# Rescheduling the final 1x1 projection (w2) of each strip, with its residual add and its store

A Trainium2 kernel in raw Bass, reviewed for correctness before it was run.

## The reference

~~~python
import numpy as np
import jax
import jax.numpy as jnp
def _softmax(x, axis=-1):
    return jax.nn.softmax(x, axis=axis)
def _gelu(x):
    return jax.nn.gelu(x, approximate=True)
def _silu(x):
    return jax.nn.silu(x)
def _sigmoid(x):
    return jax.nn.sigmoid(x)
def _layernorm(x, axis=-1, eps=1e-5):
    m = jnp.mean(x, axis=axis, keepdims=True)
    v = jnp.var(x, axis=axis, keepdims=True)
    return (x - m) / jnp.sqrt(v + eps)
def _scatter_add(tgt, idx, src, axis=0):
    return tgt.at[idx].add(src)
def _segment_sum(src, seg, n):
    return jax.ops.segment_sum(src, seg, n)
kernel_name = 'mk_conv_seq_d2_conv_nchw96_d1e003'
def setup_inputs(seed: int = 0):
    np.random.seed(seed)
    _w = jnp.asarray
    def _rec_inputs():
        import jax
        import jax.numpy as jnp
        _gk = jax.random.key(seed)
        x = -0.0001538 + 1 * jax.random.normal(jax.random.fold_in(_gk, 1), (16, 96, 64, 64), jnp.float32)
        return x
    x = _rec_inputs()
    def _L0_conv_setup():
        import jax, jax.numpy as jnp
        import numpy as np
        WS = 8
        K = 9
        BN_EPS = 1e-05
        def conv1x1(x, w, b):
            return jnp.einsum('bchw,oc->bohw', x, w) + b[None, :, None, None]
        def affine(x, s, t):
            return x * s[None, :, None, None] + t[None, :, None, None]
        def window_partition(x, ws):
            B, C, H, W = x.shape
            x = x.reshape(B, C, H // ws, ws, W // ws, ws)
            x = x.transpose(0, 2, 4, 1, 3, 5)
            return x.reshape(-1, C, ws, ws)
        def window_reverse(win, ws, B, H, W):
            C = win.shape[1]
            x = win.reshape(B, H // ws, W // ws, C, ws, ws)
            x = x.transpose(0, 3, 1, 4, 2, 5)
            return x.reshape(B, C, H, W)
        def knn_idx(nodes, k):
            nrm = jnp.maximum(jnp.linalg.norm(nodes, axis=-1, keepdims=True), 1e-12)
            xn = nodes / nrm
            sq = jnp.sum(xn * xn, axis=-1, keepdims=True)
            dist = sq - 2.0 * jnp.einsum('bnc,bmc->bnm', xn, xn) + sq.transpose(0, 2, 1)
            _, idx = jax.lax.top_k(-dist, k)
            return idx
        key = jax.random.key(seed)
        ks = jax.random.split(key, 16)
        B, C, H, W = (16, 96, 64, 64)
        O = 2 * C
        def bn(k1, k2, n):
            g = 1.0 + 0.1 * jax.random.normal(k1, (n,), jnp.float32)
            b = 0.1 * jax.random.normal(k2, (n,), jnp.float32)
            return (g, b)
        x = jax.random.normal(ks[0], (B, C, H, W), jnp.float32)
        fc1_w = 0.05 * jax.random.normal(ks[1], (C, C), jnp.float32)
        fc1_b = 0.02 * jax.random.normal(ks[2], (C,), jnp.float32)
        fc1_s, fc1_t = bn(ks[3], ks[4], C)
        ew = 0.05 * jax.random.normal(ks[5], (O, 2 * C), jnp.float32)
        eb = 0.02 * jax.random.normal(ks[6], (O,), jnp.float32)
        es, et = bn(ks[7], ks[8], O)
        fc2_w = 0.05 * jax.random.normal(ks[9], (C, O), jnp.float32)
        fc2_b = 0.02 * jax.random.normal(ks[10], (C,), jnp.float32)
        fc2_s, fc2_t = bn(ks[11], ks[12], C)
        return {'x': x, 'fc1_w': fc1_w, 'fc1_b': fc1_b, 'fc1_s': fc1_s, 'fc1_t': fc1_t, 'ew': ew, 'eb': eb, 'es': es, 'et': et, 'fc2_w': fc2_w, 'fc2_b': fc2_b, 'fc2_s': fc2_s, 'fc2_t': fc2_t}
    _L0_conv_all = _L0_conv_setup()
    _L0_conv_in = {k: v for k, v in _L0_conv_all.items() if k in ('fc1_w', 'fc1_b', 'fc1_s', 'fc1_t', 'ew', 'eb', 'es', 'et', 'fc2_w', 'fc2_b', 'fc2_s', 'fc2_t', )}
    del _L0_conv_all
    def _L1_conv_setup():
        import jax, jax.numpy as jnp
        import numpy as np
        B, C, H, W = (64, 96, 56, 56)
        HID, OUP = (576, 96)
        EPS = 1e-05
        def _bn(x, g, b, m, v):
            scale = (g * jax.lax.rsqrt(v + EPS)).reshape(1, -1, 1, 1)
            shift = (b - m * g * jax.lax.rsqrt(v + EPS)).reshape(1, -1, 1, 1)
            return x * scale + shift
        key = jax.random.key(seed)
        ks = jax.random.split(key, 16)
        n = lambda k, s, sc=1.0: jax.random.normal(k, s, dtype=jnp.float32) * sc
        u = lambda k, s: jax.random.uniform(k, s, dtype=jnp.float32, minval=0.5, maxval=1.5)
        return {'x': n(ks[0], (B, C, H, W)), 'w1': n(ks[1], (HID, C), 0.05), 'g1': u(ks[2], (HID,)), 'b1': n(ks[3], (HID,), 0.1), 'm1': n(ks[4], (HID,), 0.1), 'v1': u(ks[5], (HID,)), 'wd': n(ks[6], (HID, 1, 3, 3), 0.05), 'gd': u(ks[7], (HID,)), 'bd': n(ks[8], (HID,), 0.1), 'md': n(ks[9], (HID,), 0.1), 'vd': u(ks[10], (HID,)), 'w2': n(ks[11], (OUP, HID), 0.05), 'g2': u(ks[12], (OUP,)), 'b2': n(ks[13], (OUP,), 0.1), 'm2': n(ks[14], (OUP,), 0.1), 'v2': u(ks[15], (OUP,))}
    _L1_conv_all = _L1_conv_setup()
    _L1_conv_in = {k: v for k, v in _L1_conv_all.items() if k in ('w1', 'g1', 'b1', 'm1', 'v1', 'wd', 'gd', 'bd', 'md', 'vd', 'w2', 'g2', 'b2', 'm2', 'v2', )}
    del _L1_conv_all
    return {
        "x": x,
        "L0_conv_fc1_w": _L0_conv_in["fc1_w"],
        "L0_conv_fc1_b": _L0_conv_in["fc1_b"],
        "L0_conv_fc1_s": _L0_conv_in["fc1_s"],
        "L0_conv_fc1_t": _L0_conv_in["fc1_t"],
        "L0_conv_ew": _L0_conv_in["ew"],
        "L0_conv_eb": _L0_conv_in["eb"],
        "L0_conv_es": _L0_conv_in["es"],
        "L0_conv_et": _L0_conv_in["et"],
        "L0_conv_fc2_w": _L0_conv_in["fc2_w"],
        "L0_conv_fc2_b": _L0_conv_in["fc2_b"],
        "L0_conv_fc2_s": _L0_conv_in["fc2_s"],
        "L0_conv_fc2_t": _L0_conv_in["fc2_t"],
        "L1_conv_w1": _L1_conv_in["w1"],
        "L1_conv_g1": _L1_conv_in["g1"],
        "L1_conv_b1": _L1_conv_in["b1"],
        "L1_conv_m1": _L1_conv_in["m1"],
        "L1_conv_v1": _L1_conv_in["v1"],
        "L1_conv_wd": _L1_conv_in["wd"],
        "L1_conv_gd": _L1_conv_in["gd"],
        "L1_conv_bd": _L1_conv_in["bd"],
        "L1_conv_md": _L1_conv_in["md"],
        "L1_conv_vd": _L1_conv_in["vd"],
        "L1_conv_w2": _L1_conv_in["w2"],
        "L1_conv_g2": _L1_conv_in["g2"],
        "L1_conv_b2": _L1_conv_in["b2"],
        "L1_conv_m2": _L1_conv_in["m2"],
        "L1_conv_v2": _L1_conv_in["v2"],
    }
def reference(x, L0_conv_fc1_w, L0_conv_fc1_b, L0_conv_fc1_s, L0_conv_fc1_t, L0_conv_ew, L0_conv_eb, L0_conv_es, L0_conv_et, L0_conv_fc2_w, L0_conv_fc2_b, L0_conv_fc2_s, L0_conv_fc2_t, L1_conv_w1, L1_conv_g1, L1_conv_b1, L1_conv_m1, L1_conv_v1, L1_conv_wd, L1_conv_gd, L1_conv_bd, L1_conv_md, L1_conv_vd, L1_conv_w2, L1_conv_g2, L1_conv_b2, L1_conv_m2, L1_conv_v2):
    import jax
    import jax.numpy as jnp
    def _L0_conv_ref(x, fc1_w, fc1_b, fc1_s, fc1_t, ew, eb, es, et, fc2_w, fc2_b, fc2_s, fc2_t):
        import jax, jax.numpy as jnp
        import numpy as np
        WS = 8
        K = 9
        BN_EPS = 1e-05
        def conv1x1(x, w, b):
            return jnp.einsum('bchw,oc->bohw', x, w) + b[None, :, None, None]
        def affine(x, s, t):
            return x * s[None, :, None, None] + t[None, :, None, None]
        def window_partition(x, ws):
            B, C, H, W = x.shape
            x = x.reshape(B, C, H // ws, ws, W // ws, ws)
            x = x.transpose(0, 2, 4, 1, 3, 5)
            return x.reshape(-1, C, ws, ws)
        def window_reverse(win, ws, B, H, W):
            C = win.shape[1]
            x = win.reshape(B, H // ws, W // ws, C, ws, ws)
            x = x.transpose(0, 3, 1, 4, 2, 5)
            return x.reshape(B, C, H, W)
        def knn_idx(nodes, k):
            nrm = jnp.maximum(jnp.linalg.norm(nodes, axis=-1, keepdims=True), 1e-12)
            xn = nodes / nrm
            sq = jnp.sum(xn * xn, axis=-1, keepdims=True)
            dist = sq - 2.0 * jnp.einsum('bnc,bmc->bnm', xn, xn) + sq.transpose(0, 2, 1)
            _, idx = jax.lax.top_k(-dist, k)
            return idx
        B, C, H, W = x.shape
        tmp = x
        y = affine(conv1x1(x, fc1_w, fc1_b), fc1_s, fc1_t)
        win = window_partition(y, WS)
        Bw = win.shape[0]
        nodes = win.reshape(Bw, C, WS * WS).transpose(0, 2, 1)
        idx = jax.lax.stop_gradient(knn_idx(nodes, K))
        x_j = jax.vmap(lambda n, i: n[i])(nodes, idx)
        x_i = nodes[:, :, None, :]
        feat = jnp.concatenate([jnp.broadcast_to(x_i, x_j.shape), x_j - x_i], axis=-1)
        h = jnp.einsum('bnkc,oc->bnko', feat, ew) + eb
        h = h * es + et
        h = jax.nn.gelu(h, approximate=False)
        h = jnp.max(h, axis=2)
        O = h.shape[-1]
        win_out = h.transpose(0, 2, 1).reshape(Bw, O, WS, WS)
        y = window_reverse(win_out, WS, B, H, W)
        y = affine(conv1x1(y, fc2_w, fc2_b), fc2_s, fc2_t)
        return y + tmp
    def _L1_conv_ref(x, w1, g1, b1, m1, v1, wd, gd, bd, md, vd, w2, g2, b2, m2, v2):
        import jax, jax.numpy as jnp
        import numpy as np
        B, C, H, W = (64, 96, 56, 56)
        HID, OUP = (576, 96)
        EPS = 1e-05
        def _bn(x, g, b, m, v):
            scale = (g * jax.lax.rsqrt(v + EPS)).reshape(1, -1, 1, 1)
            shift = (b - m * g * jax.lax.rsqrt(v + EPS)).reshape(1, -1, 1, 1)
            return x * scale + shift
        h = jnp.einsum('oc,bchw->bohw', w1, x)
        h = jax.nn.relu(_bn(h, g1, b1, m1, v1))
        h = jax.lax.conv_general_dilated(h, wd, window_strides=(1, 1), padding=((1, 1), (1, 1)), feature_group_count=HID, dimension_numbers=('NCHW', 'OIHW', 'NCHW'))
        h = jax.nn.relu(_bn(h, gd, bd, md, vd))
        h = jnp.einsum('oc,bchw->bohw', w2, h)
        h = _bn(h, g2, b2, m2, v2)
        return x + h
    def _gn(v, G=32, eps=1e-5):
        B_, C_, H_, W_ = v.shape
        g = v.reshape(B_, G, C_ // G, H_, W_)
        m = jnp.mean(g, axis=(2, 3, 4), keepdims=True)
        s = jnp.var(g, axis=(2, 3, 4), keepdims=True)
        return ((g - m) / jnp.sqrt(s + eps)).reshape(v.shape)
    def _ln_c(v, eps=1e-6):
        m = jnp.mean(v, axis=1, keepdims=True)
        s = jnp.var(v, axis=1, keepdims=True)
        return (v - m) / jnp.sqrt(s + eps)
    def _ln_t(v, eps=1e-5):
        m = jnp.mean(v, axis=-1, keepdims=True)
        s = jnp.var(v, axis=-1, keepdims=True)
        return (v - m) / jnp.sqrt(s + eps)
    def _to_tokens(v):
        B_, C_, H_, W_ = v.shape
        return v.reshape(B_, C_, H_ * W_).transpose(0, 2, 1)
    def _from_tokens(t, like):
        B_, C_, H_, W_ = like.shape
        return t.transpose(0, 2, 1).reshape(B_, C_, H_, W_)
    x = _L0_conv_ref(x, L0_conv_fc1_w, L0_conv_fc1_b, L0_conv_fc1_s, L0_conv_fc1_t, L0_conv_ew, L0_conv_eb, L0_conv_es, L0_conv_et, L0_conv_fc2_w, L0_conv_fc2_b, L0_conv_fc2_s, L0_conv_fc2_t)
    x = _L1_conv_ref(x, L1_conv_w1, L1_conv_g1, L1_conv_b1, L1_conv_m1, L1_conv_v1, L1_conv_wd, L1_conv_gd, L1_conv_bd, L1_conv_md, L1_conv_vd, L1_conv_w2, L1_conv_g2, L1_conv_b2, L1_conv_m2, L1_conv_v2)
    return x
_drawn_inputs = setup_inputs
def setup_inputs(seed=0):
    import zlib
    import numpy as np
    out = dict(_drawn_inputs(seed))
    spreads = {}
    factors = {'L0_conv_fc1_b': 3.745,
     'L0_conv_eb': 5.294,
     'L0_conv_fc2_b': 2.845,
     'L1_conv_g1': 47.345,
     'L1_conv_b1': 20.315,
     'L1_conv_m1': 6.809,
     'L1_conv_v1': 152.198,
     'L1_conv_vd': 67.564,
     'L1_conv_gd': 2.932}
    for name, (base, spread) in spreads.items():
        noise = np.random.default_rng([zlib.crc32(name.encode()), seed]).standard_normal(out[name].shape)
        drawn = base * np.exp(spread * noise) if base else spread * noise
        out[name] = jnp.asarray(drawn.astype(out[name].dtype))
    for name, factor in factors.items():
        out[name] = (out[name] * factor).astype(out[name].dtype)
    return out
~~~

## The kernel before

This version passed the check below.

Parts that the change does not touch are left out, as marked.

~~~python
import concourse.bass as bass
from concourse import mybir
from contextlib import ExitStack
B, C, H, W = 16, 96, 64, 64
WS = 8
NODES = WS * WS
O = 2 * C
KN = 8
HID = 576
FULL, HALF = HID // 128, HID % 128
PAIRS = (H // WS) * (W // WS) // 2
CHUNKS = H // WS
PPC = PAIRS // CHUNKS
CW = WS * W
STRIP = 16
STRIPS = H // STRIP
SLOTS = PAIRS // STRIPS
TAPS = 9
MISC = 3
PADW = W + 2
ONE128 = 128
NPAIRS, NSTRIPS = B * PAIRS, B * STRIPS
def valid(v, n):
    return not isinstance(v, int) or 0 <= v < n
FC1_AT = {5: (0, 7), 6: (1, 0), 13: (1, 1), 14: (1, 2), 21: (1, 3), 22: (1, 4), 29: (1, 5), 30: (1, 6)}
SSQ_AT = {2: (0, 5), 3: (0, 6), 6: (0, 7), 10: (1, 0), 18: (1, 1), 19: (1, 2), 22: (1, 3), 26: (1, 4)}
FC1_FIRST = {16: (1, 0), 17: (1, 1), 18: (1, 2), 19: (1, 3), 22: (1, 4), 29: (1, 5), 30: (1, 6)}
SSQ_FIRST = {18: (1, 0), 19: (1, 1), 21: (1, 2), 22: (1, 3), 26: (1, 4)}
ROOTS_AT = 22
NORMS_AT = 7
INV_AT = {8: 0}
ROWS_AT = 9
XN_AT = {11: 0, 12: 1, 13: 2, 14: 3}
W1_AT = {-1: [(0, 0), (0, 1), (0, 2)], 0: [(1, 0)], 1: [(1, 1), (1, 2)], 2: [(2, 0), (2, 1), (2, 2)],
         3: [(3, 0), (3, 1), (3, 2)], 4: [(4, 0), (4, 2)]}
KEEP_AT = {-2: (0, 1), 2: (2, 3)}
UPPER_AT, LOWER_AT = {2: FULL}, {5: FULL}
TAP0_AT = {}
TAP0_LATE = {0: [0], 1: [1], 3: [2], 4: [3], 5: [4]}
RELU2_AT = {6: [0], 7: [1], 10: [2, 4], 11: [3]}
W2_AT = {12: 0, 14: 1, 15: 2, 16: 3}
TAP_COUNTS = [3, 4, 4, 4, 5, 5, 5, 4, 2]
PRODUCT_AT = {0: 0, 1: 1, 6: 2, 7: 3}
SUM_AT = {5: (0,), 6: (1,), 9: (2,), 10: (3,)}
SELF_AT = {2: 'self_half', 3: 'self_full', 4: 'self_half', 5: 'self_full'}
ORDER = ('ssq', 'fc1', 'inv', 'self_full', 'self_half', 'fc2', 'w1', 'w2')
ADD_AT = {o + 1: q for o, q in W2_AT.items() if q % 2 == 1}
STORE_AT = {o + 2: q for o, q in W2_AT.items() if q % 2 == 1}
FIRST = [(g, k) for k in range(1, TAPS - 1) for g in (0, 1)]
SECOND = [(2, 1), (3, 1), (2, 2), (3, 2), (4, 1), (2, 3), (3, 3), (4, 2), (2, 4), (4, 3), (3, 4), (2, 5), (4, 4), (3, 5),
          (2, 6), (4, 5), (3, 6), (2, 7), (4, 6), (3, 7), (4, 7), (4, 8)]
TAP_AT = {2 + n: (FIRST + SECOND)[sum(TAP_COUNTS[:n]):sum(TAP_COUNTS[:n + 1])]
          for n in range(len(TAP_COUNTS))}
def w1_slot(gr, m):
    return next(o for o, parts in W1_AT.items() if (gr, m) in parts)
def w1_last(t, gr):
    return (gr, 2 if t == 0 else 1 if gr < FULL else 0)
def due_in(table, b, p):
    found = []
    for o in sorted(table, reverse=True):
        if (p - o) % SLOTS == 0:
            k = (p - o) // SLOTS - 2
            if valid(STRIPS * b + k, NSTRIPS):
                found.append((o, k % STRIPS, STRIPS * b + k, table[o]))
    return found
def misc_jobs(b, p):
    jobs = []
    half = p // 16
    bi = b + half
    c0 = 4 if half == 0 else 0
    q = p % 16
    first = isinstance(b, int) and b < 0
    for kind, table in (("ssq", SSQ_FIRST if first else SSQ_AT), ("fc1", FC1_FIRST if first else FC1_AT)):
        if p in table:
            ahead, c = table[p]
            if valid(b + ahead, B):
                jobs.append((kind, b + ahead, c))
    if q in INV_AT and valid(bi, B):
        jobs.append(("inv", bi, c0 + INV_AT[q]))
    if p % SLOTS in SELF_AT and valid(b, B):
        jobs.append((SELF_AT[p % SLOTS], b, p // PPC))
    if p % 4 == 1:
        bc, c = (b, (p - 5) // 4) if p >= 5 else (b - 1, CHUNKS - 1)
        if valid(bc, B):
            jobs.append(("fc2", bc, c))
    for _, t, s, fours in due_in(W2_AT, b, p):
        jobs.append(("w2", t, s, fours))
    for _, t, s, parts in due_in(W1_AT, b, p):
        jobs += [("w1", t, s, part) for part in parts if part[1] < 2 or t == 0]
    jobs.sort(key=lambda job: ORDER.index(job[0]))
    return jobs
PART_STARTS = (0.25, 0.5, 0.75)
def part_of(jobs, part):
    return [k for k in range(len(jobs)) if sum(k >= f * len(jobs) for f in PART_STARTS) == part]
def jobs_in(b, upto=PAIRS):
    return sum(len(misc_jobs(b, p)) for p in range(16 if b < 0 else 0, upto))
PER_IMAGE = jobs_in(1)
BEFORE = {-1: 0, 0: jobs_in(-1)}
BEFORE[1] = BEFORE[0] + jobs_in(0)
for _b in range(2, B):
    BEFORE[_b] = BEFORE[1] + (_b - 1) * PER_IMAGE
BEFORE[B] = BEFORE[B - 1] + jobs_in(B - 1)
def jobs_before(b):
    return BEFORE[b] if isinstance(b, int) else BEFORE[1] + (b - 1) * PER_IMAGE
def job_at(b, p, kind, which):
    n = 0
    for pp in range(16 if isinstance(b, int) and b < 0 else 0, PAIRS):
        for j in misc_jobs(b, pp):
            n += 1
            if pp == p and j[0] == kind and j[-1] == which:
                return jobs_before(b) + n
    raise AssertionError((b, p, kind, which))
def bank_of(b, p, k):
    if not isinstance(b, int):
        b = 1
    return (jobs_in(b, p) + k) % MISC
def bank_free(b, p, k):
    if not isinstance(b, int):
        b = 1
    i = jobs_in(b, p) + k
    if i >= MISC:
        return MISC
    backs = []
    for n in [] if b < 0 else [jobs_in(0), jobs_in(1)] if b == 1 else [jobs_in(b - 1)]:
        backs += [i + n - j for j in range(n) if j % MISC == i % MISC][-1:]
    return min(backs, default=i + 1)
def when(b, p, ago):
    p -= ago
    return (b, p) if p >= 0 else (b - 1, p + PAIRS)
def tap_number(s, g, k):
    return s * len(FIRST + SECOND) + (FIRST + SECOND).index((g, k)) + 1
def last_tap(s, g):
    return tap_number(s, g, TAPS - 2 if g < FULL else TAPS - 1)
def sums_of(g, start, n):
    return slice(g * STRIP * W + start, g * STRIP * W + start + n)
def due(count):
    return not isinstance(count, int) or count > 0
def build(nc, x, p97, p128, rows97, consts, consts128, consts16, out):
    f32, f16, u32 = mybir.dt.float32, mybir.dt.float16, mybir.dt.uint32
    ALU, ACT, AX = mybir.AluOpType, mybir.ActivationFunctionType, mybir.AxisListType
    ctx = ExitStack()
    with ctx:
        def sb(name, shape, dt=f32):
            return ctx.enter_context(nc.sbuf_tensor(name, shape, dt))
        def pb(name, shape):
            return ctx.enter_context(nc.psum_tensor(name, shape, f32))
        def sem(name):
            return ctx.enter_context(nc.semaphore(name))
        w97 = sb("w97", [C + 1, P97])
        w128 = sb("w128", [128, P128])
        cst = sb("cst", [128, CF])
        ones = sb("ones", [C, 1])
        eye128 = sb("eye128", [128, 128])
        c16 = sb("c16", [128, C16], f16)
        wVU = sb("wVU", [C + 1, 3, O])
        l0sc = sb("l0sc", [C, 2])
        bn = sb("bn", [128, 3, 5])
        sc1, sh1 = sb("sc1", [128, 5]), sb("sh1", [128, 5])
        scd, shd = sb("scd", [128, 5]), sb("shd", [128, 5])
        sc2 = sb("sc2", [C, 2])
        tmp2 = sb("tmp2", [C, 2])
        zrow = sb("zrow", [128, W])
        expo = sb("expo", [128, 1])
        def col97(k):
            return w97[0:C, k:k + 1]
        fc1T = w97[0:C, 0:C]
        w1T = w97[0:C, C:C + HID]
        V97 = C + HID
        fc2T = w128[:, 0:3 * C].rearrange("p (k c) -> p k c", k=3)
        w2T = w128[:, 3 * C:9 * C].rearrange("p (g c) -> p g c", g=6)
        wd = w128[:, 9 * C:9 * C + 45].rearrange("p (g k) -> p g k", g=5)
        bnp = w128[:, 9 * C + 45:9 * C + 85].rearrange("p (n g) -> p n g", n=8)
        o_ = 9 * C + 85
        fc2s_row, g2_row, v2_row = (w128[:, o_ + k * C:o_ + (k + 1) * C] for k in range(3))
        nbias = cst[:, 0:1]
        maskw = cst[:, 1:17].rearrange("p (win k) -> p win k", win=2)
        eye = cst[:, 81:81 + NODES]
        I2 = c16[:, 0:NODES]
        Imask = c16[:, 64:128]
        negI = c16[:, 192:256]
        LK = c16[:, 256:256 + KN * 128].rearrange("p (k m) -> p k m", k=KN)
        xin = sb("xin", [C, 2, 4 * CW])
        y = sb("y", [C + 1, CHUNKS, CW])
        xn = sb("xn", [C + 1, 4, CW])
        xs = sb("xs", [C + 1, 4, CW])
        ysq = sb("ysq", [C, 2, CW])
        ssq = sb("ssq", [128, 4 * PPC])
        clamped = sb("clamped", [128, 4 * PPC])
        sqn = sb("sqn", [128, 2, 4 * PPC])
        norms = sb("norms", [128, 2, 4 * PPC])
        norm_rows = sb("norm_rows", [8 * PPC, 128])
        rows_dram = nc.dram_tensor("rows_dram", [2, 4 * CW], f32, kind="Internal").ap()
        invb = sb("invb", [C + 1, 4, CW])
        top8 = sb("top8", [128, 2, 8])
        idx = sb("idx", [128, 2, 8], u32)
        feat = sb("feat", [128, 2, 128], f16)
        featT = sb("featT", [128, 2, NODES], f16)
        VU = sb("VU", [128, 2, 2, O])
        MV = sb("MV", [128, 2, 2, KN * NODES])
        g = sb("g", [128, 2, 3, NODES, KN])
        gself = sb("gself", [128, 2, PPC, 3, NODES])
        gflat = g[:, 0].rearrange("p c n k -> p (c n k)")
        c16f = gflat[:, 0:C16]
        r97 = g[0:C + 1, 1].rearrange("p c n k -> p (c n k)")[:, 0:3 * O]
        hid = sb("hid", [128, 2, PPC, 3, NODES])
        x1 = sb("x1", [C, H, W])
        hpad = sb("hpad", [128, 5, STRIP + 2, PADW])
        acc = sb("acc", [128, 2, (2 * FULL + 1) * STRIP * W // 2])
        tapped = sb("tapped", [128, FULL, STRIP * W])
        res = sb("res", [C, 2, CW])
        pmisc = [pb(f"pmisc{k}", [128, 512]) for k in range(MISC)]
        pscore = pb("pscore", [128, 512])
        pfeat = pb("pfeat", [128, 512])
        pvu = pb("pvu", [128, 512])
        pone = pvu[:, :].rearrange("p (k n) -> p k n", k=KN)
        pg = [pb(f"pg{k}", [128, 512]) for k in range(2)]
        w97_load, param_load, consts_ready, expo_ready, bn_sqrt_in, bn_sqrt_out = (sem(n) for n in (
            "w97_load", "param_load", "consts_ready", "expo_ready", "bn_sqrt_in", "bn_sqrt_out"))
        dve_setup, act_setup = sem("dve_setup"), sem("act_setup")
        xin_load = [sem(f"xin_load{k}") for k in range(2)]
        x1_sum = [sem(f"x1_sum{k}") for k in range(4)]
        out_sum = [sem(f"out_sum{k}") for k in range(2)]
        store_done = [sem(f"store_done{k}") for k in range(2)]
        misc_ready, misc_evac = sem("misc_ready"), sem("misc_evac")
        ysq_ready, pool_step, inv_ready, rows_stored, rows_loaded, xn_ready = (sem(n) for n in (
            "ysq_ready", "pool_step", "inv_ready", "rows_stored", "rows_loaded", "xn_ready"))
        xs_ready = sem("xs_ready")
        score_ready, top8_ready, idx_ready, a_ready, feat_ready = (sem(n) for n in (
            "score_ready", "top8_ready", "idx_ready", "a_ready", "feat_ready"))
        featT_ready, featT_evac, onehot_in, onehot_ready = (sem(n) for n in (
            "featT_ready", "featT_evac", "onehot_in", "onehot_ready"))
        vu_ready, vu_evac, gather_ready, gelu_done, chunk_ready = (sem(n) for n in (
            "vu_ready", "vu_evac", "gather_ready", "gelu_done", "chunk_ready"))
        kept, kept_half = sem("kept"), sem("kept_half")
        product_done = sem("product_done")
        tap_sum = [sem(f"tap_sum{k}") for k in range(FULL)]
        sp_passed, pool_passed, dve_passed = sem("sp_passed"), sem("pool_passed"), sem("dve_passed")
        hid_ready, tap0_done, tap_done, relu_done = (sem(n) for n in (
            "hid_ready", "tap0_done", "tap_done", "relu_done"))
        block = ctx.enter_context(nc.Block())
        def image_loop(eng, image, tail):
            image(-1, 16, PAIRS)
            image(0, 0, PAIRS)
            with eng.Fori(1, B - 2, 2) as b:
                image(b, 0, PAIRS)
                image(b + 1, 0, PAIRS)
            image(B - 1, 0, PAIRS)
            image(B, 0, tail)
        @block.sync
        def _(sp):
# ... lines 251 to 276 left out
            def image(b, p0, p1):
                for p in range(p0, p1):
# ... lines 279 to 295 left out
                    for o, t, s, gr in due_in(LOWER_AT, b, p):
# ... lines 297 to 299 left out
                        sp.dma_start(hpad[64:128, gr, 0:2, :], hpad[0:64, gr, 8:10, :]).then_inc(kept_half, 16)
                    for o, t, s, q in due_in(STORE_AT, b, p):
                        sp.wait_ge(out_sum[q // 2], 16 * (s + 1))
                        sp.sem_inc(sp_passed, 1)
# ... lines 304 to 311 left out
        def _(pool):
# ... lines 313 to 371 left out
            def image(b, p0, p1):
                for p in range(p0, p1):
# ... lines 374 to 382 left out
                    for o, t, s, groups in due_in(SUM_AT, b, p):
                        for gr in groups:
                            add_product(t, s, gr)
                    for o, t, s, q in due_in(ADD_AT, b, p):
                        add_x1(b, p, o, t, s, q)
                    if p % 16 in XN_AT and valid(bi, B):
# ... lines 389 to 395 left out
        def _(pe):
# ... lines 397 to 477 left out
            def scores(b, P, p):
# ... lines 479 to 484 left out
                S = pscore[:, 0:NODES]
# ... lines 486 to 532 left out
            def image(b, p0, p1):
                for p in range(p0, p1):
                    P = PAIRS * b + p
# ... lines 536 to 566 left out
        def _(act):
# ... lines 568 to 715 left out
            def image(b, p0, p1):
                for p in range(p0, p1):
                    P = PAIRS * b + p
# ... lines 719 to 758 left out
        def _(dve):
# ... lines 760 to 778 left out
            EPS = 1e-5
# ... lines 780 to 862 left out
            def image(b, p0, p1):
                for p in range(p0, p1):
                    P = PAIRS * b + p
# ... lines 866 to 893 left out
TAIL = SLOTS + max(STORE_AT) + 1
P97 = C + HID + 12
P128 = 12 * C + 45 + 40
CF = 81 + NODES
C16 = 256 + KN * 128
def kernel(**inputs):
    import numpy as np
    import concourse.bacc as bacc
    from concourse.bass_utils import run_bass_kernel_spmd as run
    f = {k: np.ascontiguousarray(v) for k, v in inputs.items()}
    def l0(n):
        return f["L0_conv_" + n]
# ... lines 906 to 957 left out
    args = [nc.dram_tensor(f"in_{n}_dram", a.shape, mybir.dt.from_np(a.dtype), kind="ExternalInput").ap()
            for n, a in arrays.items()]
    out = nc.dram_tensor("out_0_dram", f["x"].shape, mybir.dt.float32, kind="ExternalOutput").ap()
    build(nc, *args, out)
    r = run(nc, [{f"in_{n}_dram": a for n, a in arrays.items()}], core_ids=[0])
    return r.results[0]["out_0_dram"]
~~~

## The change

The change thins the schedule of the closing 1x1 convolution of the second block. Each strip now has two w2 jobs, in slots 12 and 15, where it had four in slots 12, 14, 15 and 16. The residual add and the output store follow the second job, in slots 16 and 17. This lowers the number of shared-bank PSUM jobs per image and shortens the tail by one slot.

~~~diff
--- before.py
+++ after.py
@@ -37,16 +37,16 @@
 UPPER_AT, LOWER_AT = {2: FULL}, {5: FULL}
 TAP0_AT = {}
 TAP0_LATE = {0: [0], 1: [1], 3: [2], 4: [3], 5: [4]}
 RELU2_AT = {6: [0], 7: [1], 10: [2, 4], 11: [3]}
-W2_AT = {12: 0, 14: 1, 15: 2, 16: 3}
+W2_AT = {12: 0, 15: 1}
 TAP_COUNTS = [3, 4, 4, 4, 5, 5, 5, 4, 2]
 PRODUCT_AT = {0: 0, 1: 1, 6: 2, 7: 3}
 SUM_AT = {5: (0,), 6: (1,), 9: (2,), 10: (3,)}
 SELF_AT = {2: 'self_half', 3: 'self_full', 4: 'self_half', 5: 'self_full'}
 ORDER = ('ssq', 'fc1', 'inv', 'self_full', 'self_half', 'fc2', 'w1', 'w2')
-ADD_AT = {o + 1: q for o, q in W2_AT.items() if q % 2 == 1}
-STORE_AT = {o + 2: q for o, q in W2_AT.items() if q % 2 == 1}
+ADD_AT = {o + 1: q for o, q in W2_AT.items() if q == 1}
+STORE_AT = {o + 2: q for o, q in W2_AT.items() if q == 1}
 FIRST = [(g, k) for k in range(1, TAPS - 1) for g in (0, 1)]
 SECOND = [(2, 1), (3, 1), (2, 2), (3, 2), (4, 1), (2, 3), (3, 3), (4, 2), (2, 4), (4, 3), (3, 4), (2, 5), (4, 4), (3, 5),
           (2, 6), (4, 5), (3, 6), (2, 7), (4, 6), (3, 7), (4, 7), (4, 8)]
 TAP_AT = {2 + n: (FIRST + SECOND)[sum(TAP_COUNTS[:n]):sum(TAP_COUNTS[:n + 1])]
~~~

## The check

The check is the build for the chip, then a run in the instruction-level simulator with its race detector on. The run must end, and the outputs must be finite and agree with the reference within bounds. The ways it can end:

A. it passes
B. a data race: two accesses to the same memory (SBUF, PSUM or DRAM) that nothing orders, a PSUM bank conflict among them
C. a semaphore race: a wait that different increments can meet, or an increment or clear that is not ordered with a wait and can change what the wait sees
D. deadlock or hang: instructions wait on each other for ever, whether the build finds the cycle, the simulator stops, or the run times out
E. NaN or inf turns up in an output or on the way
F. wrong values: finite, but they differ from the reference by more than the check allows
G. a read of memory that was never written or still holds another tile's data, or an access out of bounds
H. the build refuses the kernel: no space, an operand or instruction that the hardware rules do not allow, or a check of the builder such as low-precision accumulation
I. the chip stops the program with an error

## The review, before the run

Only the tables change. The code that interprets the index `q` is unchanged, so the main question is whether that code still agrees with the tables. Several bodies are left out, so some points below are inferred from declarations.

**What `q` means.** A strip has `STRIP * W` = 1024 columns, and `res` is `[C, 2, CW]`, two halves of 512. Before, `q` ran over 0..3, and odd `q` triggered an add and a store on half `q // 2`: `sp.wait_ge(out_sum[q // 2], 16 * (s + 1))`. The job field is called `fours`, which fits four rows, or 256 columns, per job. The old `STORE_AT` was `{16: 1, 18: 3}`, so it served halves 0 and 1. The new one is `{17: 1}`, and `1 // 2` is 0. Half 1 is never computed, added or stored. Nothing in the diff widens a job to 512 columns or maps `q = 1` to half 1.

**Filters.** With `q` in {0, 1}, `q == 1` and `q % 2 == 1` select the same entry, so those two edits have no effect.

**out_sum, store_done.** Each is a pair of semaphores, one per half. Over `NSTRIPS` = 64 strips each half used to receive 64 × 16 = 1024. Now index 0 still gets 1024 and index 1 stays at 0. Any wait on index 1 blocks for ever. A closing SP wait on both `store_done[k]` is the natural end of the left-out lines 304 to 311. A guard on rewriting `x1` for odd chunks could also use `out_sum[1]`.

**sp_passed.** In the store loop `sp.sem_inc(sp_passed, 1)` runs once per store entry: 128 times before, 64 now. Its likely waiter is the Pool add, which must not raise `out_sum` again before SP has passed the previous wait. If that count assumes two passes per strip, and nothing else raises `sp_passed`, strip 2 half 0 needs 2·1 + 1 = 3 and only 2 have arrived. Pool would then stop early, and SP, ScalarE and PE would stop behind it. This is the place that deserves the least trust.

**Job counts.** Safe. `misc_jobs` drives `jobs_in`, `BEFORE` and `PER_IMAGE`, so the counts follow the table. A steady image goes from 99 jobs to 91, and image 0 from 69 to 68.

**PSUM banks.** 99 is a multiple of `MISC`, and 91 leaves 1. `bank_of` restarts at bank 0 in each image. `bank_free` looks back into the previous image and takes the smallest distance. At an image start with n = 91, job 0 reuses the bank of job 90, so the distance is 1. That is a stall, not a race. Image -1 has 13 jobs, so this distance already occurred at the start of image 0 in the old version.

**job_at.** For the add in slot 16, `when(b, p, 1)` reaches slot 15, which holds `("w2", …, 1)`, so that lookup succeeds. A left-out lookup of `("w2", …, 3)` would raise the AssertionError while building. No use of `W2_AT` other than the visible ones seems to exist.

**acc reuse.** Strip s + 2 begins tap 0 in slot 16 of strip s. The last w2 job is now in slot 15, one slot earlier, so this hazard only relaxes.

**res reuse.** Half 0 is stored in slot 17 and rewritten from slot 20. The old order of store before rewrite remains.

**Tail.** `TAIL` becomes 8 + 17 + 1 = 26, which still includes the last strip's store.

**Shapes, dtypes, numerics.** No operand changes, and the values of half 0 are computed as before.

If no wait touches the missing half, the run ends with rows 8 to 15 of every strip unwritten in `out`. The simulator fills unwritten memory with NaN, so the output would not be finite. A pass would need the unchanged code to derive the job width from the table, and the visible `q // 2` argues against that.

Chances: A 2%, B 2%, C 2%, D 62%, E 14%, F 6%, G 2%, H 9%, I 1%.

Forecast: D

## The result

The version deadlocked.

~~~text
DeadlockException: Deadlock detected!
simulate(): machine quiescent with 5 timeline(s) still parked — deadlock:
  core 0 I-17904: parked on SemWait { wait: SyncWait { sync_type: semaphore, id: 117, ant_name: Some("store_done1"), wait_mode: sem_ge_imm, wait_value: Some(1024), wait_reg: None }, receive_overhead_ns: 0 }
  core 0 I-17910: parked on SemWait { wait: SyncWait { sync_type: semaphore, id: 97, ant_name: Some("barrier_Pool_Activation_PE_DVE_SP_release"), wait_mode: sem_ge_imm, wait_value: Some(1), wait_reg: None }, receive_overhead_ns: 4 }
  core 0 I-17912: parked on SemWait { wait: SyncWait { sync_type: semaphore, id: 97, ant_name: Some("barrier_Pool_Activation_PE_DVE_SP_release"), wait_mode: sem_ge_imm, wait_value: Some(1), wait_reg: None }, receive_overhead_ns: 12 }
  core 0 I-17914: parked on SemWait { wait: SyncWait { sync_type: semaphore, id: 97, ant_name: Some("barrier_Pool_Activation_PE_DVE_SP_release"), wait_mode: sem_ge_imm, wait_value: Some(1), wait_reg: None }, receive_overhead_ns: 11 }
  core 0 I-17918: parked on SemWait { wait: SyncWait { sync_type: semaphore, id: 96, ant_name: Some("barrier_Pool_Activation_PE_DVE_SP_gather"), wait_mode: sem_ge_imm, wait_value: Some(4), wait_reg: None }, receive_overhead_ns: 8 }
  The program has branches, so an instruction said to be still to come may never run.
  Core 0: SP is stuck at I-17904 (UnconditionalBranch, just after kernel.py:306): store_done1 (Sem117) is 0 and must be >= 1024. Nothing found on this core adds to it.
  Core 0: ACT is stuck at I-17910 (EventSemaphore, just after kernel.py:653): barrier_Pool_Activation_PE_DVE_SP_release (Sem97) is 0 and must be >= 1. PL I-17919 (EventSemaphore) would add 4, but comes 1 instruction after I-17918, where PL is stuck.
  Core 0: PL is stuck at I-17918 (EventSemaphore, just after kernel.py:344): barrier_Pool_Activation_PE_DVE_SP_gather (Sem96) is 3 and must be >= 4. SP I-17915 (Drain, just after kernel.py:306) would add 1, but comes 1 instruction after I-17904, where SP is stuck.
  Core 0: PE is stuck at I-17912 (EventSemaphore, just after kernel.py:471): barrier_Pool_Activation_PE_DVE_SP_release (Sem97) is 0 and must be >= 1. PL I-17919 (EventSemaphore) would add 4, but comes 1 instruction after I-17918, where PL is stuck.
  Core 0: DVE is stuck at I-17914 (EventSemaphore, just after kernel.py:861): barrier_Pool_Activation_PE_DVE_SP_release (Sem97) is 0 and must be >= 1. PL I-17919 (EventSemaphore) would add 4, but comes 1 instruction after I-17918, where PL is stuck.
~~~

## The repair

A later version passed the same check. Against the failing version:

~~~diff
--- before.py
+++ after.py
@@ -32,26 +32,26 @@
 ROWS_AT = 9
 XN_AT = {11: 0, 12: 1, 13: 2, 14: 3}
 W1_AT = {-1: [(0, 0), (0, 1), (0, 2)], 0: [(1, 0)], 1: [(1, 1), (1, 2)], 2: [(2, 0), (2, 1), (2, 2)],
          3: [(3, 0), (3, 1), (3, 2)], 4: [(4, 0), (4, 2)]}
 KEEP_AT = {-2: (0, 1), 2: (2, 3)}
 UPPER_AT, LOWER_AT = {2: FULL}, {5: FULL}
 TAP0_AT = {}
 TAP0_LATE = {0: [0], 1: [1], 3: [2], 4: [3], 5: [4]}
 RELU2_AT = {6: [0], 7: [1], 10: [2, 4], 11: [3]}
-W2_AT = {12: 0, 15: 1}
+W2_AT = {12: 0, 14: 1, 15: 2, 16: 3}
 TAP_COUNTS = [3, 4, 4, 4, 5, 5, 5, 4, 2]
 PRODUCT_AT = {0: 0, 1: 1, 6: 2, 7: 3}
 SUM_AT = {5: (0,), 6: (1,), 9: (2,), 10: (3,)}
 SELF_AT = {2: 'self_half', 3: 'self_full', 4: 'self_half', 5: 'self_full'}
 ORDER = ('ssq', 'fc1', 'inv', 'self_full', 'self_half', 'fc2', 'w1', 'w2')
-ADD_AT = {o + 1: q for o, q in W2_AT.items() if q == 1}
-STORE_AT = {o + 2: q for o, q in W2_AT.items() if q == 1}
+ADD_AT = {o + 1: q for o, q in W2_AT.items() if q % 2 == 1}
+STORE_AT = {o + 2: q for o, q in W2_AT.items() if q % 2 == 1}
 FIRST = [(g, k) for k in range(1, TAPS - 1) for g in (0, 1)]
 SECOND = [(2, 1), (3, 1), (2, 2), (3, 2), (4, 1), (2, 3), (3, 3), (4, 2), (2, 4), (4, 3), (3, 4), (2, 5), (4, 4), (3, 5),
           (2, 6), (4, 5), (3, 6), (2, 7), (4, 6), (3, 7), (4, 7), (4, 8)]
 TAP_AT = {2 + n: (FIRST + SECOND)[sum(TAP_COUNTS[:n]):sum(TAP_COUNTS[:n + 1])]
           for n in range(len(TAP_COUNTS))}
 def w1_slot(gr, m):
     return next(o for o, parts in W1_AT.items() if (gr, m) in parts)
 def w1_last(t, gr):
     return (gr, 2 if t == 0 else 1 if gr < FULL else 0)
@@ -234,23 +234,20 @@
         kept, kept_half = sem("kept"), sem("kept_half")
         product_done = sem("product_done")
         tap_sum = [sem(f"tap_sum{k}") for k in range(FULL)]
         sp_passed, pool_passed, dve_passed = sem("sp_passed"), sem("pool_passed"), sem("dve_passed")
         hid_ready, tap0_done, tap_done, relu_done = (sem(n) for n in (
             "hid_ready", "tap0_done", "tap_done", "relu_done"))
         block = ctx.enter_context(nc.Block())
         def image_loop(eng, image, tail):
             image(-1, 16, PAIRS)
-            image(0, 0, PAIRS)
-            with eng.Fori(1, B - 2, 2) as b:
+            for b in range(B):
                 image(b, 0, PAIRS)
-                image(b + 1, 0, PAIRS)
-            image(B - 1, 0, PAIRS)
             image(B, 0, tail)
         @block.sync
         def _(sp):
             xv = x.rearrange("b c row col -> b c (row col)")
             ov = out.rearrange("b c row col -> b c (row col)")
             def load_half(b, h):
                 sp.dma_start(xin[:, h, :], xv[b, :, h * 4 * CW:(h + 1) * 4 * CW]).then_inc(xin_load[h], 16)
             sp.dma_start(w97[:, :], p97).then_inc(w97_load, 16)
             load_half(0, 0)
~~~

## Which parts matter

Each of these was run through the same check:

- only the part of the repair at lines 41 to 41 (from `W2_AT = {12: 0, 15: 1}`) of the failing version: deadlocked, as before
- only the part of the repair at lines 47 to 48 (from `ADD_AT = {o + 1: q for o, q in W2_AT.items() if q == 1}`) of the failing version: deadlocked, as before
- only the part of the repair at lines 243 to 247 (from `image(0, 0, PAIRS)`) of the failing version: deadlocked, as before
- the repair without its part at lines 41 to 41 (from `W2_AT = {12: 0, 15: 1}`) of the failing version: deadlocked, as before
- the repair without its part at lines 47 to 48 (from `ADD_AT = {o + 1: q for o, q in W2_AT.items() if q == 1}`) of the failing version: deadlocked, as before
- the repair without its part at lines 243 to 247 (from `image(0, 0, PAIRS)`) of the failing version: passed the check

## Why

The fault is in the edits to the w2 tables, and the partial runs show that either the edit to `W2_AT` or the edit to the filters alone is enough to deadlock. `W2_AT = {12: 0, 15: 1}` removes the entries 2 and 3, and the filters `if q == 1` in `ADD_AT` and `STORE_AT` accept only one job per strip. The code that uses those tables did not change.

`q` selects a buffer half through `q // 2`, as in `sp.wait_ge(out_sum[q // 2], 16 * (s + 1))`. Before the change, `STORE_AT` was `{16: 1, 18: 3}`, so each strip stored halves 0 and 1. In the failing version it is `{17: 1}`, and `1 // 2` is 0. No store is emitted for half 1. The tool agrees about `store_done1`: "Nothing found on this core adds to it."

The waited value is the full count for one half. `NSTRIPS` is 16 · 4 = 64, one store per strip adds 16, and 64 · 16 = 1024. The semaphore stands at 0.

On SP, the wait at I-17904 comes before the Drain at I-17915. On PL, the wait at I-17918 comes before I-17919. SP waits for `store_done1` and so never reaches the Drain, which would raise the gather semaphore from 3 to 4. PL therefore waits at I-17918 and never adds 4 to the release semaphore. ACT, PE and DVE wait on that release. There is no cycle. The root is one wait that nothing can meet, and the other four engines had already reached the closing barrier.

The repair puts back both the four-entry `W2_AT` and the `q % 2 == 1` filters, and the runs show that both are needed:

- With only `W2_AT` restored, the filter `q == 1` still drops entry 3. `STORE_AT` becomes `{16: 1}`, again half 0 alone, and the run deadlocked.
- With only the filters restored, the table holds just 0 and 1. `q % 2 == 1` then selects the same entry as `q == 1`, so the tables are those of the failing version, and the run deadlocked.
- The repair without either of these parts deadlocked.
- The repair without the loop part at lines 243 to 247 passed, and the loop part alone deadlocked. Replacing `Fori` by a Python loop has nothing to do with the fault.

This is a cure. It restores the jobs, adds and stores for half 1, and the outputs then agreed with the reference.

Not settled: the body of the w2 job is left out, so its 256-column width is inferred from the name `fours` and from 1024 columns per strip. The partial runs are reported only as deadlocked, without the wait that held them. The failing run stopped before any output was compared. Keeping two jobs, with the job width and the half index changed to match, might also work; this is not run.

## On a chip

It would very likely hang on the chip too, since the tool found nothing that adds to `store_done1`, which must reach 1024, and timing cannot change that; half of each strip's output would also never be stored. This rests on the code and the tool message, and on the Trainium skill's page "Debugging Trainium Hangs", which lists unsatisfiable semaphore waits among the causes of hangs.

## The review in hindsight

The review was right, and the deciding step was working `q // 2` out for the new table: "The new one is `{17: 1}`, and `1 // 2` is 0." From there it counted 1024 for index 0 and 0 for index 1, and named "A closing SP wait on both `store_done[k]`" as the natural end. That is the wait in the tool message.

It also said correctly that the filter edits change nothing while `q` stays in {0, 1}. The run with only the filters restored deadlocked as before, which agrees.

One real flaw is the choice of the place that deserves the least trust. The review chose `sp_passed` and described Pool stopping early, with SP, ScalarE and PE stopping behind it. The tool shows ACT, PL, PE and DVE all at the closing barrier, with SP alone short of it, so no wait on `sp_passed` or `out_sum` held any of them for good. That guess was conditional: it held only if a wait in a left-out body assumed two passes per strip. The firmer argument, a half index that no table entry produces, was already on the page and should have carried that label.

## What to carry to other kernels

When a table of job numbers is thinned, evaluate every expression that consumes the number, such as `q // 2` or `q % 2`, for each remaining entry, and check that all values it must cover still occur. For each semaphore in an indexed set, multiply the remaining increments over all trips and compare the total with the final wait. A filter that selects the same entries as before in the new table can still block a repair that puts back the table alone, so restore the two together.
